# A change to a kernel

A Trainium2 kernel in raw Bass. Each change is traced through the code before it is run; then its result is given, and at the end why.

## The inputs

From the reference program:

~~~python
kernel_name = 'mk_conv_seq_d1_conv_nchw512_015edc'
_drawn_inputs = setup_inputs
def setup_inputs(seed: int = 0):
    np.random.seed(seed)
    _w = jnp.asarray
    def _rec_inputs():
        import jax
        import jax.numpy as jnp
        _gk = jax.random.key(seed)
        x = -9.26e-05 + 0.9999 * jax.random.normal(jax.random.fold_in(_gk, 1), (8, 512, 96, 96), jnp.float32)
        return x
    x = _rec_inputs()
    def _L0_conv_setup():
        import jax, jax.numpy as jnp
        import numpy as np
        N, C, H, W = (8, 512, 96, 96)
        CQK = C // 8
        NEG = -1e+30
        key = jax.random.key(seed)
        ks = jax.random.split(key, 8)
        s = 0.02
        return {'x': jax.random.normal(ks[0], (N, C, H, W), dtype=jnp.float32), 'wq': jax.random.normal(ks[1], (CQK, C), dtype=jnp.float32) * s, 'bq': jax.random.normal(ks[2], (CQK,), dtype=jnp.float32) * s, 'wk': jax.random.normal(ks[3], (CQK, C), dtype=jnp.float32) * s, 'bk': jax.random.normal(ks[4], (CQK,), dtype=jnp.float32) * s, 'wv': jax.random.normal(ks[5], (C, C), dtype=jnp.float32) * s, 'bv': jax.random.normal(ks[6], (C,), dtype=jnp.float32) * s, 'gamma': jnp.float32(0.5)}
    _L0_conv_all = _L0_conv_setup()
    _L0_conv_in = {k: v for k, v in _L0_conv_all.items() if k in ('wq', 'bq', 'wk', 'bk', 'wv', 'bv', 'gamma', )}
    del _L0_conv_all
    return {
        "x": x,
        "L0_conv_wq": _L0_conv_in["wq"],
        "L0_conv_bq": _L0_conv_in["bq"],
        "L0_conv_wk": _L0_conv_in["wk"],
        "L0_conv_bk": _L0_conv_in["bk"],
        "L0_conv_wv": _L0_conv_in["wv"],
        "L0_conv_bv": _L0_conv_in["bv"],
        "L0_conv_gamma": _L0_conv_in["gamma"],
    }
def setup_inputs(seed=0):
    import zlib
    import numpy as np
    out = dict(_drawn_inputs(seed))
    spreads = {}
    factors = {'L0_conv_bq': 8.0, 'L0_conv_bk': 8.0, 'L0_conv_bv': 5.513}
    for name, (base, spread) in spreads.items():
        noise = np.random.default_rng([zlib.crc32(name.encode()), seed]).standard_normal(out[name].shape)
        drawn = base * np.exp(spread * noise) if base else spread * noise
        out[name] = jnp.asarray(drawn.astype(out[name].dtype))
    for name, factor in factors.items():
        out[name] = (out[name] * factor).astype(out[name].dtype)
    return out
~~~

## The kernel

This version passes the check below. Parts that the changes do not touch are left out, as marked.

~~~python
from contextlib import ExitStack
import concourse.bass as bass
from concourse import mybir
F32 = mybir.dt.float32
F32R = mybir.dt.float32r
F16 = mybir.dt.float16
BF16 = mybir.dt.bfloat16
U32 = mybir.dt.uint32
ALU = mybir.AluOpType
ACT = mybir.ActivationFunctionType
AX = mybir.AxisListType
P = 128
N, C, H, W = 8, 512, 96, 96
CQ = C // 8
S = 96
CH = C // P
L = 4
BL = L * S
NB = S // L
PX = H * W
XR = 4
CP = XR * 4
NP = P // CP
PS = NB // NP
KEPT = 2
POOL_CH = 2
SPILT = CH - KEPT
NEG = -1e30
P_SCALE = 4096.0
X_SCALE = 4096.0
TINY = 2.0 ** -100
EXPONENT = 0x7F800000
def walk(eng, step, tail, peel=XR):
    for t in range(peel):
        step(t, t)
    with eng.Fori(peel // XR, NB // XR) as j:
        for u in range(XR):
            step(j * XR + u, peel + u)
    for t in range(NB, NB + tail):
        step(t, t)
def loop(eng, step, unroll):
    with eng.Fori(0, NB // unroll) as j:
        for u in range(unroll):
            step(j * unroll + u, u, j)
def inside(k):
    return 0 <= k < NB
def criss_cross(nc, x, wqkT, bqk, wvT, bv, gamma, out):
    ctx = ExitStack()
    with ctx:
        def sb(name, shape, dt):
            return ctx.enter_context(nc.sbuf_tensor(name, shape, dt))
        def sem(name):
            return ctx.enter_context(nc.semaphore(name))
        row_exp_dram = nc.dram_tensor("row_exp_dram", (S, NB, BL), F32, kind="Internal").ap()
        spill_dram = nc.dram_tensor("spill_dram", (SPILT, P, PX), F32, kind="Internal").ap()
# ... lines 56 to 62 left out
        ident = sb("ident", [P, P], F32)
        ident_bf = sb("ident_bf", [S, S], BF16)
        neg_diag = sb("neg_diag", [S, L, S], BF16)
        bqk_sb = sb("bqk_sb", [P, 1], F32)
        gamma_sb = sb("gamma_sb", [P, 1], F32)
        bv_sb = sb("bv_sb", [P, CH], F32)
        gbv = sb("gbv", [P, CH], F32)
        x_ring = sb("x_ring", [P, XR, CH * BL], F32)
        x_amax = sb("x_amax", [P, NB], F32)
        scale_sb = sb("scale_sb", [P, 8], F32)
        amax1, amax_all, x_scale, x_unscale, power = (scale_sb[:, i:i + 1] for i in range(5))
        neg_max = sb("neg_max", [S, 4, L], F32)
        exp_sum = sb("exp_sum", [S, 4, L], F32)
        nmax = sb("nmax", [S, 2 * S], F32)
        esum = sb("esum", [S, 2 * S], F32)
        row_nmax, col_nmax = nmax[:, 0:S], nmax[:, S:2 * S]
        row_sum, col_sum = esum[:, 0:S], esum[:, S:2 * S]
        row_factor = sb("row_factor", [S, S], F32)
        col_factor = sb("col_factor", [S, S], F32)
        weight = sb("weight", [S, 2, BL], F32)
        kept = sb("kept", [P, KEPT, PX], F32)
        qk_all = kept[:, 0, :]
        early = kept[0:S, 0, 0:(NP - XR) * CP * S].rearrange("p (i c n) -> p i c n", i=NP - XR, c=CP)
        col_exp = kept[0:S, 1, :]
        LOWER = 2 * PX * 2 // 4
        UPPER = 2 * S * P * 2 // 4
        area = sb("area", [P, LOWER + UPPER], F32)
        AREA = nc.lookup_mloc(area).addr
        def part(at, name, shape, dt, parts=P):
            return nc.alloc_sbuf_tensor_at(name, [parts, *shape], dt, offset=AREA + 4 * at)
        HALF = CH * BL
        xr_hi = [part(i * HALF, f"xr_hi{i}", [CH, BL], F32R) for i in range(2)]
        xr_lo = [part((2 + i) * HALF, f"xr_lo{i}", [CH, BL], F32R) for i in range(2)]
        at = 4 * HALF
        row_exp = [part(at + i * BL, f"row_exp{i}", [L, S], F32, S) for i in range(4)]
        av = part(at, "av", [CH, BL], F32)
        at += 4 * BL
        qk = [part(at + i * BL, f"qk{i}", [BL], F32) for i in range(2)]
        k_low = [part(at + (2 + i) * BL, f"k_low{i}", [BL], F32, CQ) for i in range(2)]
        spill_in = [part(at + i * SPILT * BL, f"spill_in{i}", [SPILT, BL], F32) for i in range(2)]
        at += 4 * BL
        assert at <= LOWER and SPILT <= 2
        qk_col = [part(i * BL, f"qk_col{i}", [BL], F32) for i in range(4)]
        k_col = [part((4 + i) * BL, f"k_col{i}", [BL], F32, CQ) for i in range(4)]
        colw_hi = part(0, "colw_hi", [S, S], F16, S)
        colw_lo = part(PX // 2, "colw_lo", [S, S], F16, S)
        xc_hi = part(LOWER, "xc_hi", [S, P], F16, S)
        xc_lo = part(LOWER + UPPER // 2, "xc_lo", [S, P], F16, S)
        at = LOWER
        av_hi = [part(at + i * HALF, f"av_hi{i}", [CH, BL], F32R) for i in range(2)]
        at += 2 * HALF
        av_lo = [part(at + i * HALF, f"av_lo{i}", [CH, BL], F32R) for i in range(2)]
        at += 2 * HALF
        T16 = L * C // 2
        xt_hi = [part(at + i * T16, f"xt_hi{i}", [L, C], F16, S) for i in range(2)]
# ... lines 118 to 122 left out
        roww_hi = [part(at + i * BL // 2, f"roww_hi{i}", [BL], F16, S) for i in range(2)]
        at += BL
        roww_lo = [part(at + i * BL // 2, f"roww_lo{i}", [BL], F16, S) for i in range(2)]
        at += BL
        assert at <= LOWER + UPPER
        bank = [ctx.enter_context(nc.psum_tensor(f"bank{i}", [P, 512], F32)) for i in range(8)]
        qk_ps = [bank[0][:, 0:BL], bank[1][:, 0:BL]]
        e_ps = [bank[2 + i][0:S, 0:BL] for i in range(4)]
        stat_ps = bank[6][0:S, 0:2 * S]
        factor_ps = bank[7][0:S, 0:S]
        colw_ps = [bank[4][0:S, 0:BL], bank[5][0:S, 0:BL]]
        col_ps = [bank[i][:, 0:BL] for i in range(4)]
        xt_ps = [bank[4][0:S, :], bank[5][0:S, :]]
        roww_ps = bank[6][0:S, 0:BL]
        row_ps = [bank[0][:, 0:BL], bank[1][:, 0:BL]]
        v_ps = [bank[2][:, 0:BL], bank[3][:, 0:BL]]
        SEED = 1
        s_const = sem("const_loaded")
# ... lines 141 to 148 left out
        s_xhi = sem("xr_hi_ready")
        s_xlo = sem("xr_lo_first_ready")
        s_xlo2 = sem("xr_lo_second_ready")
        s_amax = sem("x_amax_ready")
        s_qk = sem("qk_projected")
        s_qkev = sem("qk_evacuated")
        s_big = sem("qk_kept")
        s_colqk = sem("qk_column_ready")
        s_klow = sem("k_low_ready")
        s_e = sem("energy_ready")
        s_nmax = sem("neg_max_ready")
        s_exp = sem("exp_ready")
        s_stat = sem("stats_kept")
        s_passed = sem("waits_passed")
        s_mkept = sem("neg_max_kept")
        s_rstore = [sem(f"row_exp_stored{i}") for i in range(XR)]
        s_sall = sem("amax_all_ready")
        s_statT = sem("col_stats_transposed")
        s_dve = sem("dve_chain")
        s_fexp = sem("factor_exp_ready")
        s_fT = sem("col_factor_transposed")
        s_colf = sem("col_factor_ready")
        s_cw = sem("col_weight_ready")
        s_cwT = sem("col_weight_transposed")
        s_cwhi = sem("colw_hi_ready")
        s_cwlo = sem("colw_lo_ready")
# ... lines 175 to 196 left out
        AMAX_AT, SCALE_AT, MAX_AT, COL_FACTOR_AT, CHAIN = 1, 6, 10, 16, 17
        COLS_FIRST = [NB + g * NP - (NP - XR) * (g > 1) for g in range(CH)]
        OUT_FIRST = NB + CH * NP - (NP - XR)
        XPI = OUT_FIRST + NB
        LPS = XPI // XR
        def x_loaded(eng, n, first, b, k):
            eng.wait_ge(s_xin[k % XR], 16 * (n * LPS + first // XR + (b - k % XR) // XR + 1)
                        if isinstance(b, int) else (n * LPS + first // XR + 1) * 16 + (b - k % XR) * (16 // XR))
        def piece_of(g, i, k):
            if g == 1 and i >= XR:
                return early[:, i - XR, :, :]
            return x_ring[0:S, k % XR, :].rearrange("p (c n) -> p c n", c=CP)
        def slot_stored(eng, sems, n, b, k):
            eng.wait_ge(sems[k % XR], 16 * SEED + n * (16 * NB // XR) + (b - k % XR) * (16 // XR))
        def all_stored(eng, sems, n):
            for s in sems:
                eng.wait_ge(s, 16 * SEED + n * (16 * NB // XR))
        def alone(eng):
            eng.sem_inc(s_passed, 1)
        block = ctx.enter_context(nc.Block())
        @block.sync
        def _(sp):
# ... lines 219 to 228 left out
            def load_rows(n, b, k):
                sp.dma_start(x_ring[:, k % XR, :].rearrange("p (c n) -> p c n", c=CH),
                             x_rows[n, b]).then_inc(s_xin[k % XR], 16)
            def load_cols(n, i, k):
                sp.dma_start(x_ring[0:S, k % XR, :].rearrange("p (c n) -> p c n", c=CP),
                             x_cols[n, i]).then_inc(s_xin[k % XR], 16)
            def image(n, more):
                def rows_step(t, k):
                    if XR <= k < NB + XR:
                        sp.wait_ge(s_xlo, n * NB + t - (XR - 1))
                        sp.wait_ge(s_xlo2, n * NB + t - (XR - 1))
                        sp.wait_ge(s_amax, n * NB + t - (XR - 1))
                        alone(sp)
                        if inside(k):
                            load_rows(n, t, k)
                        else:
                            load_cols(n, t - NB, k)
                    if inside(k - 8):
                        sp.wait_ge(s_exp, n * (2 * NB) + t - 7)
                        sp.dma_start(row_exp_dram[:, t - 8, :],
                                     row_exp[k % 4][:, :, :].rearrange("p l n -> p (l n)")).then_inc(s_rstore[k % 4], 16)
                walk(sp, rows_step, 8, 2 * XR)
                def load_piece(g, i, before):
                    sp.wait_ge(s_xclo, n * (CH * NP) + before)
                    load_cols(n, g * NP + i, i)
                def spill(g):
                    sp.wait_ge(s_evA, SEED + n * (CH * NB // 2) + (g + 1) * (NB // 2))
                    sp.wait_ge(s_evD, SEED + n * (CH * NB // 2) + (g + 1) * (NB // 2))
                    sp.dma_start(spill_dram[g], kept[:, (g + 1) % KEPT, :]).then_inc(s_spill[g], 16)
                for i in range(XR, NP):
                    load_piece(0, i, i - XR + 1)
# ... lines 260 to 263 left out
                for i in range(XR, NP):
                    sp.dma_start(early[:, i - XR, :, :], x_cols[n, NP + i]).then_inc(s_early, 16)
                spill(0)
                for i in range(NP):
# ... lines 268 to 271 left out
                for b in range(XR):
                    sp.wait_ge(s_xclo, n * (CH * NP) + CH * NP - XR + 1 + b)
                    load_rows(n, b, b)
                def out_step(t, k):
# ... lines 276 to 310 left out
        def _(pool):
            pool.memset(ident[:, :], 0.0).then_inc(s_id0, 1)
            pool.memset(ident_bf[:, :], 0.0).then_inc(s_id0, 1)
            pool.memset(neg_diag[:, :, :], 0.0).then_inc(s_id0, 1)
# ... lines 315 to 321 left out
            with pool.Fori(0, N) as n:
                def rows_step(t, k):
                    if inside(k):
                        x_loaded(pool, n, 0, t, k)
                        pool.wait_ge(s_xhi, n * NB + t + 1)
                        pool.tensor_tensor(xr_lo[k % 2][:, 0:POOL_CH, :].rearrange("p c n -> p (c n)"),
                                           x_ring[:, k % XR, 0:POOL_CH * BL],
                                           xr_hi[k % 2][:, 0:POOL_CH, :].rearrange("p c n -> p (c n)").bitcast(F32),
                                           ALU.subtract).then_inc(s_xlo, 1)
                    if inside(k - 2):
                        pool.wait_ge(s_qkev, n * NB + t - 1)
                        alone(pool)
                        pool.tensor_copy(qk_all[:, bass.ds((t - 2) * BL, BL)], qk[k % 2][:, :]).then_inc(s_big, 1)
                walk(pool, rows_step, 2)
                pool.wait_ge(s_dve, n * CHAIN + AMAX_AT)
                alone(pool)
                pool.partition_all_reduce(amax_all, amax1, P, bass.bass_isa.ReduceOp.max).then_inc(s_sall, 1)
                qk_by_col = qk_all.rearrange("p (y x) -> p x y", x=S)
                pool.wait_ge(s_big, (n + 1) * NB)
                alone(pool)
                def cols_step(t, k, j):
                    pool.wait_ge(s_e, n * (2 * NB) + NB + t - 3)
                    alone(pool)
                    pool.tensor_copy(qk_col[k % 4][:, :].rearrange("p (l y) -> p l y", l=L),
                                     qk_by_col[:, bass.ds(t * L, L), :]).then_inc(s_colqk, 1)
                loop(pool, cols_step, XR)
                pool.wait_ge(s_colf, n + 1)
                col_exp3 = col_exp.rearrange("p (x y) -> p x y", y=S)
                def colw_step(t, k):
                    if k >= 2:
                        pool.wait_ge(s_cwT, n * NB + t - 1)
                    pool.tensor_tensor(weight[:, k % 2, :].rearrange("p (l n) -> p l n", l=L),
                                       col_exp3[:, bass.ds(t * L, L), :],
                                       col_factor[:, bass.ds(t * L, L)].unsqueeze(2).to_broadcast([S, L, S]),
                                       ALU.mult).then_inc(s_cw, 1)
                walk(pool, colw_step, 0)
                pool.wait_ge(s_dve, (n + 1) * CHAIN)
                def out_step(t, k):
                    if inside(k):
                        pool.wait_ge(s_rin[k % 2], n * (8 * NB) + (t - k % 2) * 8 + 16)
                        if k >= 2:
                            pool.wait_ge(s_rwT, n * NB + t - 1)
                        else:
                            pool.wait_ge(s_cwT, (n + 1) * NB)
                        pool.tensor_tensor(weight[:, k % 2, :].rearrange("p (l n) -> p l n", l=L),
                                           row_exp_in[k % 2][:, :].rearrange("p (l n) -> p l n", l=L),
                                           row_factor[:, bass.ds(t * L, L)].unsqueeze(2).to_broadcast([S, L, S]),
                                           ALU.mult).then_inc(s_rw, 1)
                    if inside(k - 2):
                        for c in range(CH):
                            pool.wait_ge(s_avhi, n * (CH * NB) + (t - 2) * CH + c + 1)
# ... lines 373 to 376 left out
        def _(act):
# ... lines 378 to 380 left out
            wqk_in = x_ring[:, 2, 0:CH * P].rearrange("p (c n) -> p c n", c=CH)
            act.activation(wv_hi[:, :, :], wv_in, ACT.Copy, scale=gamma_sb[:, 0:1]).then_inc(s_whi, 1)
            act.activation(wqk_hi[:, :, :], wqk_in, ACT.Copy).then_inc(s_whi, 1)
            with act.Fori(0, N) as n:
                def exps(t, k, first, dest):
                    act.wait_ge(s_nmax, n * (2 * NB) + first + t + 1)
                    for r in range(L):
                        last = act.activation(dest[:, r, :], e_ps[k % 4][:, r * S:(r + 1) * S], ACT.Exp,
                                              bias=neg_max[:, k % 4, r:r + 1], accum_out=exp_sum[:, k % 4, r:r + 1])
                    last.then_inc(s_exp, 1)
                def rows_step(t, k):
                    if inside(k):
                        x_loaded(act, n, 0, t, k)
                        if k >= 2:
                            act.wait_ge(s_qk, n * NB + t - 1)
                        act.activation(xr_hi[k % 2][:, :, :].rearrange("p c n -> p (c n)"), x_ring[:, k % XR, :],
                                       ACT.Copy).then_inc(s_xhi, 1)
                    if inside(k - 2):
                        act.wait_ge(s_qk, n * NB + t - 1)
                        if k - 2 >= 2:
                            act.wait_ge(s_big, n * NB + t - 3)
                            act.wait_ge(s_e, n * (2 * NB) + t - 3)
                        act.activation(qk[k % 2][:, :], qk_ps[k % 2], ACT.Identity,
                                       bias=bqk_sb[:, 0:1]).then_inc(s_qkev, 1)
                    if inside(k - 5):
                        if k - 5 >= 4:
                            slot_stored(act, s_rstore, n, t - 5, k - 5)
                            act.wait_ge(s_stat, n * (2 * NB) + t - 8)
                        exps(t - 5, k - 5, 0, row_exp[(k - 5) % 4][:, :, :])
                walk(act, rows_step, 5, 3 * XR)
                col_exp3 = col_exp.rearrange("p (x y) -> p x y", y=S)
                def split_piece(g, i, k):
                    if g == 1 and i >= XR:
                        act.wait_ge(s_early, (n + 1) * (16 * (NP - XR)))
                    else:
                        x_loaded(act, n, COLS_FIRST[g], i, k)
                    act.activation(xc_hi[:, :, bass.ds(i * CP, CP)].rearrange("p x c -> p c x"),
                                   piece_of(g, i, k), ACT.Copy,
                                   scale=x_scale[0:S, :]).then_inc(s_xchi, 1)
                act.wait_ge(s_dve, n * CHAIN + SCALE_AT)
                def cols_step(t, k, j):
                    if k % PS == 0:
                        split_piece(0, j * XR + k // PS, k // PS)
                    act.wait_ge(s_stat, n * (2 * NB) + NB + t - 3)
                    exps(t, k, NB, col_exp3[:, bass.ds(t * L, L), :])
                loop(act, cols_step, PS * XR)
                act.wait_ge(s_dve, n * CHAIN + MAX_AT)
                act.activation(row_nmax, row_nmax, ACT.Exp).then_inc(s_fexp, 1)
                act.activation(row_factor[:, :], row_factor[:, :], ACT.Exp).then_inc(s_fexp, 1)
                all_stored(act, s_rstore, n + 1)
                def colw_step(t, k):
                    act.wait_ge(s_cwT, n * NB + t + 1)
                    act.activation(colw_hi[:, bass.ds(t * L, L), :],
                                   colw_ps[k % 2].rearrange("p (l n) -> p l n", l=L), ACT.Copy).then_inc(s_cwhi, 1)
                walk(act, colw_step, 0)
                for g in range(CH):
                    if g >= KEPT:
                        act.wait_ge(s_spill[g - KEPT], n * 16 + 16)
                    kept_by_col = kept[:, (g + 1) % KEPT, :].rearrange("p (y x) -> p x y", x=S)
                    with act.Fori(0, NB // 4) as j:
                        for u in (0, 2):
                            act.wait_ge(s_col, SEED + n * (CH * NB) + g * NB + j * 4 + u + 1)
                            act.activation(kept_by_col[:, bass.ds(j * (4 * L) + u * L, L), :],
                                           col_ps[u].rearrange("p (l n) -> p l n", l=L), ACT.Copy,
                                           scale=x_unscale).then_inc(s_evA, 1)
# ... lines 446 to 449 left out
                def row_weights(t, k):
                    act.wait_ge(s_rwT, n * NB + t + 1)
                    act.activation(roww_hi[k % 2][:, :], roww_ps, ACT.Copy).then_inc(s_rwhi, 1)
                act.wait_ge(s_col, SEED + (n + 1) * (CH * NB))
                def out_step(t, k):
# ... lines 455 to 459 left out
                    for r in range(4):
# ... lines 461 to 464 left out
                        if inside(k - 1):
                            act.wait_ge(s_av, n * (CH * NB) + (t - 1) * CH + r + 1)
                            if k - 1 >= 2 and r == 0:
                                act.wait_ge(s_v, SEED + n * (CH * NB) + (t - 2) * CH)
                            act.activation(av_hi[(k - 1) % 2][:, r, :], av[:, r, :], ACT.Copy).then_inc(s_avhi, 1)
                    if k == 0:
                        row_weights(t, k)
                walk(act, out_step, 1)
        @block.vector
        def _(dve):
# ... lines 475 to 483 left out
                                     op1=ALU.subtract).then_inc(s_wlo, 1)
            dve.tensor_tensor(wqk_lo[:, :, :], wqk_in, wqk_hi[:, :, :].bitcast(F32), ALU.subtract).then_inc(s_wlo, 1)
            with dve.Fori(0, N) as n:
                def line_max(b, k):
                    dve.wait_ge(s_e, n * (2 * NB) + b + 1)
                    if k >= 4:
                        dve.wait_ge(s_exp, n * (2 * NB) + b - 3)
                    dve.tensor_reduce(neg_max[:, k % 4, :], e_ps[k % 4].rearrange("p (l n) -> p l n", l=L), AX.X,
                                      ALU.max, negate=True).then_inc(s_nmax, 1)
                    dve.wait_ge(s_nmax, n * (2 * NB) + b + 1)
                    dve.tensor_copy(nmax[:, bass.ds(b * L, L)], neg_max[:, k % 4, :]).then_inc(s_mkept, 1)
                def line_sum(b, k):
                    dve.wait_ge(s_exp, n * (2 * NB) + b + 1)
                    dve.tensor_copy(esum[:, bass.ds(b * L, L)], exp_sum[:, k % 4, :]).then_inc(s_stat, 1)
                def rows_step(t, k):
                    if inside(k):
                        x_loaded(dve, n, 0, t, k)
                        dve.wait_ge(s_xhi, n * NB + t + 1)
                        dve.tensor_tensor(xr_lo[k % 2][:, POOL_CH:CH, :].rearrange("p c n -> p (c n)"),
                                          x_ring[:, k % XR, POOL_CH * BL:CH * BL],
                                          xr_hi[k % 2][:, POOL_CH:CH, :].rearrange("p c n -> p (c n)").bitcast(F32),
                                          ALU.subtract).then_inc(s_xlo2, 1)
                        dve.tensor_reduce(x_amax[:, bass.ds(t, 1)], x_ring[:, k % XR, :], AX.X, ALU.max,
                                          apply_absolute_value=True).then_inc(s_amax, 1)
                    if inside(k - 2):
                        dve.wait_ge(s_qkev, n * NB + t - 1)
                        if k - 2 >= 2:
                            dve.wait_ge(s_e, n * (2 * NB) + t - 3)
                        dve.tensor_copy(k_low[k % 2][:, :], qk[k % 2][CQ:2 * CQ, :]).then_inc(s_klow, 1)
                    if inside(k - 4):
                        line_max(t - 4, k - 4)
                    if inside(k - 6):
                        line_sum(t - 6, k - 6)
                walk(dve, rows_step, 2, 3 * XR)
                done = [0]
                def chain(ins):
                    done[0] += 1
                    ins.then_inc(s_dve, 1)
                    dve.wait_ge(s_dve, n * CHAIN + done[0])
# ... lines 523 to 533 left out
                def split_piece(g, i, k):
                    dve.wait_ge(s_xchi, n * (CH * NP) + g * NP + i + 1)
                    cols = xc_lo[:, :, bass.ds(i * CP, CP)], xc_hi[:, :, bass.ds(i * CP, CP)]
                    lo, hi = (v.rearrange("p x c -> p c x") for v in cols)
                    dve.scalar_tensor_tensor(out=lo, in0=piece_of(g, i, k),
                                             scalar=x_scale[0:S, :], in1=hi, op0=ALU.mult,
                                             op1=ALU.subtract).then_inc(s_xclo, 1)
                def cols_step(t, k, j):
                    dve.wait_ge(s_colqk, n * NB + t + 1)
                    dve.wait_ge(s_e, n * (2 * NB) + NB + t - 3)
                    dve.tensor_copy(k_col[k % 4][:, :], qk_col[k % 4][CQ:2 * CQ, :]).then_inc(s_klow, 1)
                    line_max(NB + t - 2, 4 + k - 2 + 4)
                    line_sum(NB + t - 4, 4 + k - 4 + 4)
                    if k % PS == PS - 1:
                        split_piece(0, j * XR + k // PS, k // PS)
                alone(dve)
                loop(dve, cols_step, PS * XR)
                line_max(2 * NB - 2, 2 * NB - 2)
                line_sum(2 * NB - 4, 2 * NB - 4)
                line_max(2 * NB - 1, 2 * NB - 1)
                for b in range(2 * NB - 3, 2 * NB):
                    line_sum(b, b)
                dve.wait_ge(s_mkept, (n + 1) * (2 * NB))
                dve.wait_ge(s_stat, (n + 1) * (2 * NB))
                dve.wait_ge(s_statT, n + 1)
                joint = weight[:, 0, 0:S]
                col_sumT = weight[:, 0, S:2 * S]
                chain(dve.tensor_tensor(joint, stat_ps[:, 0:S], row_nmax, ALU.min))
                chain(dve.tensor_copy(col_sumT, stat_ps[:, S:2 * S]))
                chain(dve.tensor_tensor(row_nmax, joint, row_nmax, ALU.subtract))
                chain(dve.tensor_tensor(row_factor[:, :], joint, stat_ps[:, 0:S], ALU.subtract))
                assert done[0] == MAX_AT
# ... lines 566 to 572 left out
                assert done[0] == COL_FACTOR_AT
                chain(dve.tensor_tensor(row_factor[:, :], row_nmax, joint, ALU.mult))
                assert done[0] == CHAIN
                dve.wait_ge(s_fT, n + 1)
                dve.tensor_copy(col_factor[:, :], factor_ps).then_inc(s_colf, 1)
                def colw_step(t, k):
                    dve.wait_ge(s_cwhi, n * NB + t + 1)
                    dve.tensor_tensor(colw_lo[:, bass.ds(t * L, L), :],
                                      colw_ps[k % 2].rearrange("p (l n) -> p l n", l=L),
                                      colw_hi[:, bass.ds(t * L, L), :], ALU.subtract).then_inc(s_cwlo, 1)
                walk(dve, colw_step, 0)
                for g in range(CH):
                    if g >= KEPT:
                        dve.wait_ge(s_spill[g - KEPT], n * 16 + 16)
                        alone(dve)
                    kept_by_col = kept[:, (g + 1) % KEPT, :].rearrange("p (y x) -> p x y", x=S)
                    with dve.Fori(0, NB // 4) as j:
                        for u in (1, 3):
# ... lines 591 to 598 left out
                def row_weights(t, k):
                    dve.wait_ge(s_rwhi, n * NB + t + 1)
                    dve.tensor_tensor(roww_lo[k % 2][:, :], roww_ps, roww_hi[k % 2][:, :],
                                      ALU.subtract).then_inc(s_rwlo, 1)
# ... lines 603 to 632 left out
        def _(pe):
# ... lines 634 to 637 left out
            with pe.Fori(0, N) as n:
                def energies(t, k, first, masked, q, kk):
                    pe.wait_ge(s_klow, n * (2 * NB) + first + t + 1)
                    if k >= 4 or first:
                        pe.wait_ge(s_exp, n * (2 * NB) + first + t - 3)
                    if masked:
                        pe.matmul(e_ps[k % 4], ident_bf[:, :], neg_diag[:, :, :].rearrange("p l n -> p (l n)"),
                                  start=True, stop=False)
                    for r in range(L):
                        line = slice(r * S, (r + 1) * S)
                        last = pe.matmul(e_ps[k % 4][:, line], q[0:CQ, line], kk[:, line],
                                         start=not masked, stop=not masked or r == L - 1)
                    last.then_inc(s_e, 1)
                def rows_step(t, k):
                    if inside(k):
                        pe.wait_ge(s_xlo, n * NB + t + 1)
                        pe.wait_ge(s_xlo2, n * NB + t + 1)
                        if k >= 2:
                            pe.wait_ge(s_qkev, n * NB + t - 1)
                        for c in range(CH):
                            for i, (w, m) in enumerate(((wqk_hi, xr_hi), (wqk_lo, xr_hi), (wqk_hi, xr_lo))):
                                last = pe.matmul(qk_ps[k % 2], w[:, c, :], m[k % 2][:, c, :],
                                                 start=c == 0 and i == 0, stop=c == CH - 1 and i == 2)
                        last.then_inc(s_qk, 1)
                    if inside(k - 2):
                        energies(t - 2, k - 2, 0, False, qk[k % 2], k_low[k % 2])
                walk(pe, rows_step, 2)
                def cols_step(t, k, j):
                    energies(t, k, NB, True, qk_col[k % 4], k_col[k % 4])
                loop(pe, cols_step, XR)
                pe.wait_ge(s_stat, (n + 1) * (2 * NB))
                pe.wait_ge(s_mkept, (n + 1) * (2 * NB))
                pe.transpose(stat_ps[:, 0:S], col_nmax, ident[0:S, 0:S])
                pe.transpose(stat_ps[:, S:2 * S], col_sum, ident[0:S, 0:S]).then_inc(s_statT, 1)
                pe.wait_ge(s_dve, n * CHAIN + COL_FACTOR_AT)
                pe.transpose(factor_ps, weight[:, 0, S:2 * S], ident[0:S, 0:S]).then_inc(s_fT, 1)
                def colw_step(t, k):
                    pe.wait_ge(s_cw, n * NB + t + 1)
                    if k >= 2:
                        pe.wait_ge(s_cwlo, n * NB + t - 1)
                    for r in range(L):
                        line = slice(r * S, (r + 1) * S)
                        last = pe.transpose(colw_ps[k % 2][:, line], weight[:, k % 2, line], ident[0:S, 0:S])
                    last.then_inc(s_cwT, 1)
                walk(pe, colw_step, 0)
                pe.wait_ge(s_cwlo, (n + 1) * NB)
                alone(pe)
                with pe.Fori(0, CH) as g:
                    pe.wait_ge(s_xclo, n * (CH * NP) + g * NP + NP)
                    pe.wait_ge(s_evA, SEED + n * (CH * NB // 2) + g * (NB // 2))
                    pe.wait_ge(s_evD, SEED + n * (CH * NB // 2) + g * (NB // 2))
                    for b in range(NB):
# ... lines 690 to 692 left out
                        for r in range(L):
                            col = b * L + r
                            for i, (w, m) in enumerate(((xc_hi, colw_hi), (xc_hi, colw_lo), (xc_lo, colw_hi))):
                                last = pe.matmul(col_ps[b % 4][:, r * S:(r + 1) * S], w[:, col, :], m[:, col, :],
                                                 start=i == 0, stop=i == 2)
                        last.then_inc(s_col, 1)
                def row_weights(t, k):
                    pe.wait_ge(s_rw, n * NB + t + 1)
                    if k >= 1:
                        pe.wait_ge(s_rwlo, n * NB + t)
                    for r in range(L):
                        line = slice(r * S, (r + 1) * S)
                        last = pe.transpose(roww_ps[:, line], weight[:, k % 2, line], ident[0:S, 0:S])
                    last.then_inc(s_rwT, 1)
                def out_step(t, k):
                    if inside(k):
# ... lines 709 to 711 left out
                    for r in range(4):
                        if inside(k):
                            if k >= 1 or r >= 2:
                                pe.wait_ge(s_xtlo, n * (L * NB) + t * L + r - 1)
                            for c in range(CH):
                                last = pe.transpose(xt_ps[r % 2][:, c * P:(c + 1) * P],
                                                    x_ring[:, k % XR, c * BL + r * S:c * BL + (r + 1) * S],
                                                    ident[:, :])
                            last.then_inc(s_xT, 1)
                        if inside(k - 1):
                            s = (k - 1) % 2
# ... lines 723 to 727 left out
                            for row in range(L):
                                line = slice(row * S, (row + 1) * S)
                                for i, (w, m) in enumerate(((xt_hi, roww_hi), (xt_hi, roww_lo), (xt_lo, roww_hi))):
                                    last = pe.matmul(row_ps[r % 2][:, line], w[s][:, row, r * P:(r + 1) * P],
                                                     m[s][:, line], start=i == 0, stop=i == 2)
                            last.then_inc(s_row, 1)
                        if inside(k - 2):
                            s = (k - 2) % 2
                            if k - 2 >= 1 or r >= 2:
                                pe.wait_ge(s_out, n * (CH * NB) + (t - 2) * CH + r - 1)
                            for c in range(CH):
                                if r == 0:
                                    pe.wait_ge(s_avlo, n * (CH * NB) + (t - 2) * CH + c + 1)
                                for i, (w, m) in enumerate(((wv_hi, av_hi), (wv_lo, av_hi), (wv_hi, av_lo))):
                                    last = pe.matmul(v_ps[r % 2], w[:, c, r * P:(r + 1) * P], m[s][:, c, :],
                                                     start=c == 0 and i == 0, stop=c == CH - 1 and i == 2)
                            last.then_inc(s_v, 1)
                    if k == 0:
                        row_weights(t, k)
                walk(pe, out_step, 2)
def kernel(**inputs):
# ... lines 749 to 762 left out
    for name, a in laid.items():
        arrays[f"in_{name}"] = a
        args.append(nc.dram_tensor(f"in_{name}", a.shape, _mybir.dt.from_np(a.dtype), kind="ExternalInput").ap())
    args.append(nc.dram_tensor("out_0", (N, C, H, W), _mybir.dt.float32, kind="ExternalOutput").ap())
# ... lines 767 to 770 left out
~~~

## The check

Each version is built for the chip and then run in the instruction-level simulator with its race detector on. The run must end, and the outputs must be finite and agree with the reference within bounds. A version can fail by a data race, a semaphore race, a deadlock, NaN or inf, wrong values, a read of memory that it has not written, or a refusal by the build. The simulator fills memory that was never written with NaN and refuses most reads of bytes that still belong to an earlier tile. The race detector takes semaphore waits and drains, with what follows from them, as order. Queue order serves between TensorE's matmuls and transposes, except in the row-tile case below; on another engine it does not order a compute instruction's write after an earlier compute instruction's read, whatever the distance. It also counts as data races, when nothing orders them, two engines on one PSUM bank and 32-partition quadrant, reads included; two matmuls from different row tiles of one tiling mode into one bank and quadrant; and two Pool instructions in which different Q7 cores both read or both write the same 16 partitions, the cores being counted from each operand's start partition. A wait on an engine's compute instruction covers its earlier compute instructions. Most reads of SBUF or PSUM bytes last written under another tensor's name are refused, padding included.

## Change 1, to the kernel above

~~~diff
--- before.py
+++ after.py
@@ -23,7 +23,7 @@
 NP = P // CP
 PS = NB // NP
 KEPT = 2
-POOL_CH = 2
+POOL_CH = 3
 SPILT = CH - KEPT
 NEG = -1e30
 P_SCALE = 4096.0
@@ -71,12 +71,11 @@
         x_amax = sb("x_amax", [P, NB], F32)
         scale_sb = sb("scale_sb", [P, 8], F32)
         amax1, amax_all, x_scale, x_unscale, power = (scale_sb[:, i:i + 1] for i in range(5))
-        neg_max = sb("neg_max", [S, 4, L], F32)
-        exp_sum = sb("exp_sum", [S, 4, L], F32)
-        nmax = sb("nmax", [S, 2 * S], F32)
-        esum = sb("esum", [S, 2 * S], F32)
-        row_nmax, col_nmax = nmax[:, 0:S], nmax[:, S:2 * S]
-        row_sum, col_sum = esum[:, 0:S], esum[:, S:2 * S]
+        block_stats = sb("block_stats", [S, 4, 2, L], F32)
+        neg_max, exp_sum = block_stats[:, :, 0, :], block_stats[:, :, 1, :]
+        stats = sb("stats", [S, 2, 2 * S], F32)
+        row_nmax, col_nmax = stats[:, 0, 0:S], stats[:, 0, S:2 * S]
+        row_sum, col_sum = stats[:, 1, 0:S], stats[:, 1, S:2 * S]
         row_factor = sb("row_factor", [S, S], F32)
         col_factor = sb("col_factor", [S, S], F32)
         weight = sb("weight", [S, 2, BL], F32)
@@ -97,13 +96,15 @@
         row_exp = [part(at + i * BL, f"row_exp{i}", [L, S], F32, S) for i in range(4)]
         av = part(at, "av", [CH, BL], F32)
         at += 4 * BL
-        qk = [part(at + i * BL, f"qk{i}", [BL], F32) for i in range(2)]
+        q_low = [part(at + i * BL, f"q_low{i}", [BL], F32, CQ) for i in range(2)]
         k_low = [part(at + (2 + i) * BL, f"k_low{i}", [BL], F32, CQ) for i in range(2)]
         spill_in = [part(at + i * SPILT * BL, f"spill_in{i}", [SPILT, BL], F32) for i in range(2)]
         at += 4 * BL
         assert at <= LOWER and SPILT <= 2
         qk_col = [part(i * BL, f"qk_col{i}", [BL], F32) for i in range(4)]
         k_col = [part((4 + i) * BL, f"k_col{i}", [BL], F32, CQ) for i in range(4)]
+        COLW_AT = (NP - XR) * CP * S
+        col_weight = kept[0:S, 0, COLW_AT:COLW_AT + 4 * BL].rearrange("p (i n) -> p i n", i=4)
         colw_hi = part(0, "colw_hi", [S, S], F16, S)
         colw_lo = part(PX // 2, "colw_lo", [S, S], F16, S)
         xc_hi = part(LOWER, "xc_hi", [S, P], F16, S)
@@ -130,7 +131,7 @@
         e_ps = [bank[2 + i][0:S, 0:BL] for i in range(4)]
         stat_ps = bank[6][0:S, 0:2 * S]
         factor_ps = bank[7][0:S, 0:S]
-        colw_ps = [bank[4][0:S, 0:BL], bank[5][0:S, 0:BL]]
+        colw_ps = [bank[i][0:S, 0:BL] for i in range(4)]
         col_ps = [bank[i][:, 0:BL] for i in range(4)]
         xt_ps = [bank[4][0:S, :], bank[5][0:S, :]]
         roww_ps = bank[6][0:S, 0:BL]
@@ -152,15 +153,14 @@
         s_amax = sem("x_amax_ready")
         s_qk = sem("qk_projected")
         s_qkev = sem("qk_evacuated")
-        s_big = sem("qk_kept")
         s_colqk = sem("qk_column_ready")
+        s_qlow = sem("q_low_ready")
         s_klow = sem("k_low_ready")
         s_e = sem("energy_ready")
         s_nmax = sem("neg_max_ready")
         s_exp = sem("exp_ready")
         s_stat = sem("stats_kept")
         s_passed = sem("waits_passed")
-        s_mkept = sem("neg_max_kept")
         s_rstore = [sem(f"row_exp_stored{i}") for i in range(XR)]
         s_sall = sem("amax_all_ready")
         s_statT = sem("col_stats_transposed")
@@ -328,16 +328,12 @@
                                            x_ring[:, k % XR, 0:POOL_CH * BL],
                                            xr_hi[k % 2][:, 0:POOL_CH, :].rearrange("p c n -> p (c n)").bitcast(F32),
                                            ALU.subtract).then_inc(s_xlo, 1)
-                    if inside(k - 2):
-                        pool.wait_ge(s_qkev, n * NB + t - 1)
-                        alone(pool)
-                        pool.tensor_copy(qk_all[:, bass.ds((t - 2) * BL, BL)], qk[k % 2][:, :]).then_inc(s_big, 1)
-                walk(pool, rows_step, 2)
+                walk(pool, rows_step, 0)
                 pool.wait_ge(s_dve, n * CHAIN + AMAX_AT)
                 alone(pool)
                 pool.partition_all_reduce(amax_all, amax1, P, bass.bass_isa.ReduceOp.max).then_inc(s_sall, 1)
                 qk_by_col = qk_all.rearrange("p (y x) -> p x y", x=S)
-                pool.wait_ge(s_big, (n + 1) * NB)
+                pool.wait_ge(s_qkev, (n + 1) * NB)
                 alone(pool)
                 def cols_step(t, k, j):
                     pool.wait_ge(s_e, n * (2 * NB) + NB + t - 3)
@@ -348,9 +344,9 @@
                 pool.wait_ge(s_colf, n + 1)
                 col_exp3 = col_exp.rearrange("p (x y) -> p x y", y=S)
                 def colw_step(t, k):
-                    if k >= 2:
-                        pool.wait_ge(s_cwT, n * NB + t - 1)
-                    pool.tensor_tensor(weight[:, k % 2, :].rearrange("p (l n) -> p l n", l=L),
+                    if k >= 4:
+                        pool.wait_ge(s_cwT, n * NB + t - 3)
+                    pool.tensor_tensor(col_weight[:, k % 4, :].rearrange("p (l n) -> p l n", l=L),
                                        col_exp3[:, bass.ds(t * L, L), :],
                                        col_factor[:, bass.ds(t * L, L)].unsqueeze(2).to_broadcast([S, L, S]),
                                        ALU.mult).then_inc(s_cw, 1)
@@ -361,8 +357,6 @@
                         pool.wait_ge(s_rin[k % 2], n * (8 * NB) + (t - k % 2) * 8 + 16)
                         if k >= 2:
                             pool.wait_ge(s_rwT, n * NB + t - 1)
-                        else:
-                            pool.wait_ge(s_cwT, (n + 1) * NB)
                         pool.tensor_tensor(weight[:, k % 2, :].rearrange("p (l n) -> p l n", l=L),
                                            row_exp_in[k % 2][:, :].rearrange("p (l n) -> p l n", l=L),
                                            row_factor[:, bass.ds(t * L, L)].unsqueeze(2).to_broadcast([S, L, S]),
@@ -397,10 +391,7 @@
                                        ACT.Copy).then_inc(s_xhi, 1)
                     if inside(k - 2):
                         act.wait_ge(s_qk, n * NB + t - 1)
-                        if k - 2 >= 2:
-                            act.wait_ge(s_big, n * NB + t - 3)
-                            act.wait_ge(s_e, n * (2 * NB) + t - 3)
-                        act.activation(qk[k % 2][:, :], qk_ps[k % 2], ACT.Identity,
+                        act.activation(qk_all[:, bass.ds((t - 2) * BL, BL)], qk_ps[k % 2], ACT.Identity,
                                        bias=bqk_sb[:, 0:1]).then_inc(s_qkev, 1)
                     if inside(k - 5):
                         if k - 5 >= 4:
@@ -431,7 +422,7 @@
                 def colw_step(t, k):
                     act.wait_ge(s_cwT, n * NB + t + 1)
                     act.activation(colw_hi[:, bass.ds(t * L, L), :],
-                                   colw_ps[k % 2].rearrange("p (l n) -> p l n", l=L), ACT.Copy).then_inc(s_cwhi, 1)
+                                   colw_ps[k % 4].rearrange("p (l n) -> p l n", l=L), ACT.Copy).then_inc(s_cwhi, 1)
                 walk(act, colw_step, 0)
                 for g in range(CH):
                     if g >= KEPT:
@@ -487,14 +478,12 @@
                 def line_max(b, k):
                     dve.wait_ge(s_e, n * (2 * NB) + b + 1)
                     if k >= 4:
-                        dve.wait_ge(s_exp, n * (2 * NB) + b - 3)
+                        dve.wait_ge(s_stat, n * (2 * NB) + b - 3)
                     dve.tensor_reduce(neg_max[:, k % 4, :], e_ps[k % 4].rearrange("p (l n) -> p l n", l=L), AX.X,
                                       ALU.max, negate=True).then_inc(s_nmax, 1)
-                    dve.wait_ge(s_nmax, n * (2 * NB) + b + 1)
-                    dve.tensor_copy(nmax[:, bass.ds(b * L, L)], neg_max[:, k % 4, :]).then_inc(s_mkept, 1)
-                def line_sum(b, k):
+                def keep_stats(b, k):
                     dve.wait_ge(s_exp, n * (2 * NB) + b + 1)
-                    dve.tensor_copy(esum[:, bass.ds(b * L, L)], exp_sum[:, k % 4, :]).then_inc(s_stat, 1)
+                    dve.tensor_copy(stats[:, :, bass.ds(b * L, L)], block_stats[:, k % 4, :, :]).then_inc(s_stat, 1)
                 def rows_step(t, k):
                     if inside(k):
                         x_loaded(dve, n, 0, t, k)
@@ -509,11 +498,13 @@
                         dve.wait_ge(s_qkev, n * NB + t - 1)
                         if k - 2 >= 2:
                             dve.wait_ge(s_e, n * (2 * NB) + t - 3)
-                        dve.tensor_copy(k_low[k % 2][:, :], qk[k % 2][CQ:2 * CQ, :]).then_inc(s_klow, 1)
+                        dve.tensor_copy(q_low[k % 2][:, :], qk_all[0:CQ, bass.ds((t - 2) * BL, BL)]).then_inc(s_qlow, 1)
+                        dve.tensor_copy(k_low[k % 2][:, :],
+                                        qk_all[CQ:2 * CQ, bass.ds((t - 2) * BL, BL)]).then_inc(s_klow, 1)
                     if inside(k - 4):
                         line_max(t - 4, k - 4)
                     if inside(k - 6):
-                        line_sum(t - 6, k - 6)
+                        keep_stats(t - 6, k - 6)
                 walk(dve, rows_step, 2, 3 * XR)
                 done = [0]
                 def chain(ins):
@@ -542,18 +533,17 @@
                     dve.wait_ge(s_colqk, n * NB + t + 1)
                     dve.wait_ge(s_e, n * (2 * NB) + NB + t - 3)
                     dve.tensor_copy(k_col[k % 4][:, :], qk_col[k % 4][CQ:2 * CQ, :]).then_inc(s_klow, 1)
-                    line_max(NB + t - 2, 4 + k - 2 + 4)
-                    line_sum(NB + t - 4, 4 + k - 4 + 4)
+                    line_max(NB + t - 1, 4 + k - 1)
+                    keep_stats(NB + t - 3, 4 + k - 3)
                     if k % PS == PS - 1:
                         split_piece(0, j * XR + k // PS, k // PS)
+                line_max(NB - 2, NB - 2)
+                keep_stats(NB - 4, NB - 4)
                 alone(dve)
                 loop(dve, cols_step, PS * XR)
-                line_max(2 * NB - 2, 2 * NB - 2)
-                line_sum(2 * NB - 4, 2 * NB - 4)
                 line_max(2 * NB - 1, 2 * NB - 1)
                 for b in range(2 * NB - 3, 2 * NB):
-                    line_sum(b, b)
-                dve.wait_ge(s_mkept, (n + 1) * (2 * NB))
+                    keep_stats(b, b)
                 dve.wait_ge(s_stat, (n + 1) * (2 * NB))
                 dve.wait_ge(s_statT, n + 1)
                 joint = weight[:, 0, 0:S]
@@ -578,7 +568,7 @@
                 def colw_step(t, k):
                     dve.wait_ge(s_cwhi, n * NB + t + 1)
                     dve.tensor_tensor(colw_lo[:, bass.ds(t * L, L), :],
-                                      colw_ps[k % 2].rearrange("p (l n) -> p l n", l=L),
+                                      colw_ps[k % 4].rearrange("p (l n) -> p l n", l=L),
                                       colw_hi[:, bass.ds(t * L, L), :], ALU.subtract).then_inc(s_cwlo, 1)
                 walk(dve, colw_step, 0)
                 for g in range(CH):
@@ -660,24 +650,24 @@
                                                  start=c == 0 and i == 0, stop=c == CH - 1 and i == 2)
                         last.then_inc(s_qk, 1)
                     if inside(k - 2):
-                        energies(t - 2, k - 2, 0, False, qk[k % 2], k_low[k % 2])
+                        pe.wait_ge(s_qlow, n * NB + t - 1)
+                        energies(t - 2, k - 2, 0, False, q_low[k % 2], k_low[k % 2])
                 walk(pe, rows_step, 2)
                 def cols_step(t, k, j):
                     energies(t, k, NB, True, qk_col[k % 4], k_col[k % 4])
                 loop(pe, cols_step, XR)
                 pe.wait_ge(s_stat, (n + 1) * (2 * NB))
-                pe.wait_ge(s_mkept, (n + 1) * (2 * NB))
                 pe.transpose(stat_ps[:, 0:S], col_nmax, ident[0:S, 0:S])
                 pe.transpose(stat_ps[:, S:2 * S], col_sum, ident[0:S, 0:S]).then_inc(s_statT, 1)
                 pe.wait_ge(s_dve, n * CHAIN + COL_FACTOR_AT)
                 pe.transpose(factor_ps, weight[:, 0, S:2 * S], ident[0:S, 0:S]).then_inc(s_fT, 1)
                 def colw_step(t, k):
                     pe.wait_ge(s_cw, n * NB + t + 1)
-                    if k >= 2:
-                        pe.wait_ge(s_cwlo, n * NB + t - 1)
+                    if k >= 4:
+                        pe.wait_ge(s_cwlo, n * NB + t - 3)
                     for r in range(L):
                         line = slice(r * S, (r + 1) * S)
-                        last = pe.transpose(colw_ps[k % 2][:, line], weight[:, k % 2, line], ident[0:S, 0:S])
+                        last = pe.transpose(colw_ps[k % 4][:, line], col_weight[:, k % 4, line], ident[0:S, 0:S])
                     last.then_inc(s_cwT, 1)
                 walk(pe, colw_step, 0)
                 pe.wait_ge(s_cwlo, (n + 1) * NB)
~~~

### Trace

1. The hunks in order:
- `POOL_CH = 3`: Pool subtracts chunks 0..2 of `xr_lo`, DVE chunk 3.
- `block_stats` [96,4,2,4] and `stats` [96,2,192] replace four tensors.
- `q_low` (64 partitions) takes the bytes of `qk`. `col_weight` is a view of `kept[:,0]`.
- `colw_ps` moves from banks 4,5 to banks 0..3.
- `s_big` and `s_mkept` go; `s_qlow` comes.
- Pool: no qk copy; waits on `s_qkev`; four-slot `col_weight`; the `s_cwT` wait in `out_step` goes.
- ACT: writes `qk_all` directly without the `s_big` and `s_e` waits; bank `k % 4`.
- DVE: `line_max` waits on `s_stat`; `keep_stats` merges two copies; a `q_low` copy is added; the column lag shrinks.
- PE: `s_qlow` wait, `q_low` operand, four colw slots.

2. POOL_CH. NB=24, BL=384. Pool writes columns 0:1152 and DVE 1152:1536, which is complete and disjoint. Both increments are still awaited by PE and SP. Pool rewriting `xr_lo[k%2]` waits `s_xhi` ≥ t+1. ACT had waited `s_qk` ≥ t-1, so PE's block t-2 is done. This closes.

3. Shapes of the stats. `stats[:, :, ds(b*L, L)]` is [96,2,4], as is `block_stats[:, k%4, :, :]`. The last b is 47, columns 188..191, in bounds. Each bias is [96,1]. Total bytes match the old tensors.

4. Are all 48 blocks covered once? The rows walk runs t to 25: `line_max` 0..21, `keep_stats` 0..19. Then come `line_max(22)` and `keep_stats(20)`. Column step t does `line_max(23+t)` and `keep_stats(21+t)`, t=0..23, reaching 46 and 44. The tail does 47 and 45..47. Slots: b=23+t gives (t+3)%4, and the code has (3+k)%4. b=21+t gives (t+1)%4, and the code has (k+1)%4. The unroll is PS*XR = 12, a multiple of 4, so the second trip agrees.

5. Does `keep_stats` read `neg_max` after DVE's own write without order? It waits `s_exp` ≥ b+1. ACT had waited `s_nmax` ≥ b+1 before those exps, so the DVE write is complete. The removed `s_nmax` wait is replaced by this path. `s_stat` now covers both halves, so dropping the `s_mkept` waits on PE and DVE loses nothing.

6. `if k >= 4` in `line_max`: column step k=0 passes `4 + k - 1` = 3, so there is no `s_stat` wait. Does slot 3 get rewritten while DVE's `keep_stats(b-4)` still reads it? A queue does not order a write after a read on DVE.
- First trip, b=23: the earlier reader is `keep_stats(19)`, at rows t=25. After that walk, DVE runs chain instructions; MAX_AT=10 with four printed chains puts six in the partly hidden stretch, each followed by a wait on `s_dve`. Also, Pool waits `s_dve` ≥ AMAX_AT before its column copies, and DVE waits `s_colqk` ≥ 1 before `line_max(23)`. Both cover `keep_stats(19)`.
- Second trip, t=12, b=35: the reader is `keep_stats(31)`, at t=10. `line_max(34)` only waited `s_stat` ≥ 31, one short. But `line_max(35)` waits `s_e` ≥ 36. PE's block 35 waited `s_klow` ≥ 36, which is DVE's `k_col` copy of t=11, issued after `keep_stats(31)`. A wait on that copy covers the earlier instruction, so the order holds.
- ACT's reads of slot 3 for b-4 are covered by PE's `s_exp` ≥ b-3 before block b.
The missing wait is harmless.

7. Does ACT overwrite `exp_sum` before it is kept? Rows wait `s_stat` ≥ t-8, meaning keep of b-4. Columns wait `s_stat` ≥ 24+t-3, also b-4. Both are sufficient.

8. Deadlock across the new lag. DVE step t needs energies of column t-1, which need the `k_col` of t-1 and exps of t-5. `keep_stats` needs exps of column t-3, whose max was made at DVE step t-2. ACT exps of t needs keep of b-4, made at DVE step t-1. ACT's exps(23) needs `line_max(23)` at DVE t=0. That needs `s_colqk` ≥ 1; Pool needs `s_qkev` 24 (ACT t=25, before exps(20)) and `s_e` ≥ 21. No cycle. The split at DVE t=3i+2 waits for ACT's piece at its t=3i; that needs only max 24+3i-1, made at DVE t=3i. It advances.

9. `qk_all` written by ACT. DVE reads after `s_qkev` ≥ t-1, and Pool after all 24. Is it ordered after the last image's use of `kept[:,0]`? ACT waits `s_spill` for g=1, and in `out_step` `s_av` through block 23; the `av` producer's lines are left out, but `av` is the accumulated value that kept feeds. Pool cannot read PSUM and so cannot be that producer; the printed ACT wait then covers it. The `early` DMA waits are hidden. DVE's q and k reads lead through `s_klow`, PE and `s_e` to Pool's last column copies, so they complete before column reads of `qk_all` end.

10. Pool's `qk_col` write over `xr_hi[0]`: `s_qkev` ≥ 24 implies `s_qk` 24, which implies `s_xlo` and `s_xlo2` 24. All readers are done, including Pool's own.

11. `q_low`: DVE waits `s_e` ≥ t-3 for block t-2, so blocks up to t-4 are read. Both operands lie on partitions 0..63. PE waits `s_qlow` ≥ t-1 and `s_klow`. The bytes alias `spill_in[0]`; q_low is written under its own name each time before PE reads. The previous users are behind `s_qkev`, which follows ACT's full `s_av` wait.

12. `col_weight`: offset 4·16·96 = 6144, end 7680 of 9216. `early` ends at 6144, so they are disjoint. Does Pool write over its own unfinished `qk_all` reads? It waits `s_colf`, and DVE had waited `s_colqk` 24 before that. Slot reuse: k=4 waits `s_cwT` ≥ 1. Group 1's evacuation into `kept[:,0]` comes after ACT has waited `s_cwT` 24, and DVE through `s_cwhi` 24.

13. Banks 0..3 for colw. PE has waited `s_stat` 48, so every exps and max on banks 2,3 is done, and the qk reads of banks 0,1 as well. PE at t=4 waits `s_cwlo` ≥ 1. DVE reads a bank only after `s_cwhi`, while ACT moves on to another bank. The column matmuls follow `s_cwlo` 24. As the Trainium skill states under PSUM, collisions are per bank and quadrant; none is open here.

14. The removed `s_cwT` wait in `out_step`: `weight` now holds only DVE temporaries and PE's factor operand. Pool waits `s_dve` ≥ (n+1)·17, and `s_colf` implies `s_fT`. Both users are covered before slot 0 is rewritten.

15. Weighing: the riskiest access is the unguarded `line_max(35)` write of slot 3. It is closed by `s_klow` ≥ 36 feeding `s_e` ≥ 36. Next is ACT's `qk_all` write, closed by `s_av`, with some hidden lines. The forecast is that the version passes.

Verdict before the run: it passes the check (chance of passing: 88 in 100).

### Result

The version passed the check.

## Why change 1 passed

A near version failed with a data race:

~~~text
RaceCondition: Single-core race (core 0)
WRITE(block_stats) without proper synchronization with prior op READ(block_stats) which is DVE instruction #31, but this WRITE is only synchronized with DVE instructions through #30.
Prior Instruction I-3483 : DVE TensorCopy wait:S[exp_ready]>=R[DVE_tmp_3447] out=[dt.float32@stats_set:[[384, 96], [192, 2], [1, 4]]] in=[dt.float32@block_stats_set:[[32, 96], [1, 8]]]  update:S[stats_kept]++1
Current Instruction I-3518 : DVE TensorReduce wait:S[exp_ready]>=R[DVE_tmp_3447] out=[dt.float32@block_stats_set:[[32, 96], [1, 4]]] in=[dt.float32@bank2_set:[[512, 96], [96, 4], [1, 96]]] op=AluOpType.max axis=AxisListType.X negate=True  update:S[neg_max_ready]++1
~~~

From that version to this one:

~~~diff
--- before.py
+++ after.py
@@ -479,5 +479,5 @@
                     dve.wait_ge(s_e, n * (2 * NB) + b + 1)
                     if k >= 4:
-                        dve.wait_ge(s_exp, n * (2 * NB) + b - 3)
+                        dve.wait_ge(s_stat, n * (2 * NB) + b - 3)
                     dve.tensor_reduce(neg_max[:, k % 4, :], e_ps[k % 4].rearrange("p (l n) -> p l n", l=L), AX.X,
                                       ALU.max, negate=True).then_inc(s_nmax, 1)
~~~

The delicate place is the four-slot `block_stats` ring. `keep_stats` now reads both `neg_max` and `exp_sum` in one DVE copy, and `line_max(b)` later rewrites the `neg_max` half of the slot read by `keep_stats(b-4)`. The check's stated rule is that DVE queue order does not put a write after an earlier read. The line `dve.wait_ge(s_stat, n * (2 * NB) + b - 3)` waits for that copy itself.

The near version waits on `s_exp` instead, which proves that ACT finished, not that this copy did. Its message names the TensorCopy that updates `stats_kept` and a later TensorReduce reading `bank2_set`. The pair is likely `keep_stats(0)` and `line_max(4)`. The copy is the last DVE instruction of step 6. Block 4's energies reach back only to the `k_low` copy earlier in that step, and `s_xhi` for block 8 reaches `line_max(2)` through `exps(2)`. That fits "through #30" with the copy at #31.

Before the change the reduce did not share this reader: `exp_sum`, copied late, was written by ACT, and `neg_max` had its own early copy.

Two column calls, blocks 23 and 35, skip the `s_stat` wait because `4 + k - 1` is 3. For block 35, `s_e` ≥ 36 follows the `k_col` copy with `s_klow` ≥ 36, issued after `keep_stats(31)`. For block 23, the `s_dve` and `s_colqk` chain covers `keep_stats(19)`.

On a chip. No chip run of this version is shown, and a pass in the simulator leaves that open.

The trace in hindsight. Step 6 decided it: it named the write-after-read on DVE and closed the two column calls that lack the wait. Recounted, blocks 23 and 35, readers at t=25 and t=10, and `s_klow` ≥ 36 all hold. Its treatment of ordinary calls is only implied, through the remark that block 34's wait is "one short" for block 35; the row-phase pair that the near version broke was not traced.

Step 9 rests on left-out lines for the `av` producer and the `early` waits, and step 11 leans on the same `s_av` argument. The pass settles those doubts for the simulator only. Step 6 also infers six chained instructions from hidden lines, though its `s_dve`, `s_colqk` path does not need that number.

To carry over. When two DVE copies out of a reused slot are merged into a later one, check that the next DVE write of that slot comes after an explicit drain or a wait that covers the merged copy, such as one on its own semaphore or on a later DVE compute instruction, and not just a wait on the producer's. Check separately each unrolled call whose small index skips that wait.
